# A change to a kernel

A Trainium2 kernel in raw Bass. Each change is traced through the code before it is run; then its result is given, and at the end why.

## The inputs

The reference program's inputs, by name, type and shape:

~~~text
L0_attn_x: float32 [16, 256, 128]
L0_attn_W_qkv: float32 [128, 384]
L0_attn_ln_gamma: float32 [8]
L0_attn_ln_beta: float32 [8]
L0_attn_W_proj: float32 [128, 128]
L0_attn_b_proj: float32 [128]
L0_ffn_Wqkv: float32 [6, 128, 3072]
L0_ffn_q_scale: float32 [6, 64]
L0_ffn_k_scale: float32 [6, 64]
L0_ffn_Wo: float32 [6, 1024, 128]
L0_ffn_ln_g: float32 [6, 128]
L0_ffn_ln_b: float32 [6, 128]
L0_ffn_W1: float32 [6, 128, 682]
L0_ffn_b1: float32 [6, 682]
L0_ffn_W2: float32 [6, 341, 128]
L0_ffn_b2: float32 [6, 128]
~~~

## The kernel

This version passes the check below. Parts that the changes do not touch are left out, as marked.

~~~python
import numpy as np
import concourse.bass as bass
from concourse import mybir
from contextlib import ExitStack
F32 = mybir.dt.float32
F32R = mybir.dt.float32r
I32 = mybir.dt.int32
ALU = mybir.AluOpType
ACT = mybir.ActivationFunctionType
AX = mybir.AxisListType
P = 128
SEQS, LEN, DM = 16, 256, 128
TOKENS = SEQS * LEN
BLOCKS = LEN // P
TILES = TOKENS // P
W1N, H1, DH1 = 64, 16, 8
DEPTH, HEADS, DH, WIN = 6, 16, 64, 32
INNER = HEADS * DH
PAIRS = HEADS // 2
UNIT = 512
KEYS = 2 * WIN
RING = 4
NBLOCKS = SEQS * BLOCKS
NORMS = 2 * HEADS + BLOCKS
QK_SCALE = 8.0
LN_EPS = 1e-5
HID = int(DM * 4 * 2 / 3)
HTILE = [(0, 128), (128, 128), (256, HID - 256)]
GROUP = 2 * LEN
DRAIN = 12
GROUPS = TOKENS // GROUP
NEG = 3.0e38
LN_IN_SCALE = 65536.0
HALF_LOG = 5.545177444479562
def consts():
    half = np.arange(0, DH, 2, dtype=np.float32)
    inv_freq = (np.float32(1.0) / np.float32(10000.0) ** (half / np.float32(DH))).astype(np.float32)
    t = np.arange(LEN, dtype=np.float32)
    freqs = (t[:, None] * inv_freq[None, :]).astype(np.float32)
    freqs = np.concatenate([freqs, freqs], -1)
    base = (half + np.float32(0.4 * DH)) / np.float32(1.4 * DH)
    power = (t - LEN // 2) / np.float32(WIN // 2)
    scale = (base[None, :].astype(np.float32) ** power[:, None]).astype(np.float32)
    scale = np.concatenate([scale, scale], -1)
    sign = np.concatenate([-np.ones(DH // 2), np.ones(DH // 2)]).astype(np.float32)
    cos, sin = np.cos(freqs), np.sin(freqs)
    rot = np.stack([QK_SCALE * cos * scale, QK_SCALE * sin * scale * sign,
                    cos / scale, sin / scale * sign]).astype(np.float32)
    rot = rot.reshape(4, BLOCKS, P, DH).transpose(2, 0, 1, 3).copy()
# ... lines 50 to 57 left out
def build(nc, x_in, w_first, wqkv, wo, qkscale, fw1, fw2, vectors, c_rot, c_small, out):
    ctx = ExitStack()
    with ctx:
        def sb(name, shape, dt=F32):
            return ctx.enter_context(nc.sbuf_tensor(name, shape, dt))
        def sem(name):
            return ctx.enter_context(nc.semaphore(name))
        X1 = sb("X1", [P, TILES, DM])
        xT = sb("xT", [P, TOKENS])
        rot = sb("rot", [P, 4, BLOCKS, DH])
        MW = BLOCKS * 2 * KEYS
# ... lines 69 to 89 left out
        qk = sb("qk", [P, 2, 2, INNER])
# ... lines 91 to 96 left out
        VA = sb("VA", [P, RING, INNER])
        VB = sb("VB", [P, RING, INNER])
# ... lines 99 to 102 left out
        PT = sb("PT", [P, PAIRS, P])
# ... lines 104 to 114 left out
        PA0, PA1, PB, PC = (ctx.enter_context(nc.psum_tensor(f"pair{i}", [P, 1024], F32)) for i in range(4))
        banks = [x[:, k * 512:(k + 1) * 512] for x in (PA0, PA1, PB, PC) for k in range(2)]
        STEP = {
            "q_done": 1, "k_done": 1, "v_done": 1, "squared": 2, "rotated": 2, "summed": 2, "guarded": 1, "ln_done": 1,
            "seeded": 1, "newton": 3, "normed": 1, "added": 2, "scaled": 2, "qkT_done": 2, "qkT_kept": 2, "s_done": 1,
            "maxed": 1, "masked": 1, "shifted": 1, "exp_done": 1, "rows_summed": 1, "inverted": 1, "weighed": 1, "pT_done": 1,
            "pT_kept": 1, "av_done": 1, "o_kept": 1, "y_done": 1, "x_updated": 1, "v_kept": 1,
        }
        PER_SEQ = {
            "xs_hi": 2, "xs_ready": 2, "turned": 1, "measured": 1, "averaged": 1, "centred": 1, "varied": 1, "xn_done": 1,
            "turned_back": 1, "x_kept": 1, "low_done": 1, "w1_done": 3, "gelu_done": 3, "gated": 3, "w2_done": 1, "x_done": 1,
        }
        LOADS = ("wq_loaded", "qks_loaded", "wo_loaded", "fw1_loaded", "w2_loaded", "g_loaded", "b1_loaded", "b2_loaded")
        PARTS = ("wq_high", "wq_low_q", "wq_low_k", "wq_low_v", "tabled", "w1_high", "w1_ready")
        ONCE = ("w_loaded", "c_loaded", "rot_loaded", "x_in0", "x_in1", "x_in2", "x_in3", "w_summed", "w_meant", "w_centred", "v_zeroed", "v_cleared")
        FIRST = {
            "a_stats": 1, "a_aggr": 1, "a_xn": 1, "a_xT_done": 1, "a_xT_kept": 1, "a_qkv_done": 1, "a_squared": 1, "a_v_kept": 2,
            "a_summed": 1, "a_eps": 2, "a_ln": 1, "a_seed": 1, "a_newton": 3, "a_normed": 1, "a_biased": 1, "a_qkn": 1,
            "a_qkT_done": 1, "a_q_kept": 1, "a_k_kept": 1, "a_spread": 1, "a_scored": 1, "a_maxed": 1, "a_shifted": 1,
            "a_exp": 1, "a_pT_done": 1, "a_pT_kept": 1, "a_pv_done": 1, "a_inverse": 1, "a_divided": 1, "a_oT_done": 1,
            "a_oT_kept": 1, "a_y_done": 1, "a_resid": 1, "a_stats2": 1, "a_aggr2": 1, "a_z": 1, "a_zT_done": 1, "a_zT_kept": 1,
        }
        S = {n: sem(n) for n in (*STEP, *PER_SEQ, *LOADS, *PARTS, *ONCE, *FIRST, "xf0", "xf1", "vb0", "vb1", "vb2", "vb3", "phase",
                                 "stored", "opened", "o_copied", "o_t", "o_sum", "zeroed",
                                 "cleared", "waited")}
        def apart(e):
            e.sem_inc(S["waited"], 1)
        def give_ahead(e):
            for n in ("o_t", "o_sum"):
                e.sem_inc(S[n], 1)
            e.sem_inc(S["phase"], PHASE_AHEAD)
            e.sem_inc(S["x_done"], SEQS)
        ENGINES = 4
        PHASE_AHEAD = ENGINES + 1
        def meet(e, number):
            e.drain().then_inc(S["phase"], 1)
            e.wait_ge(S["phase"], number * ENGINES + PHASE_AHEAD)
            apart(e)
        block = ctx.enter_context(nc.Block())
        w_qkv = w1_raw[:, 0:3 * P]
        w_proj = w1_raw[:, 3 * P:4 * P]
        bias_out = w1_raw[:, 4 * P:5 * P]
        gamma, beta = w1_raw[:, 5 * P:5 * P + 1], w1_raw[:, 5 * P + 1:5 * P + 2]
        flat = lambda x: (x.rearrange("p a b c -> p (a b c)") if len(x.shape) == 4
                          else x.rearrange("p a b -> p (a b)"))
        vec_half = sb("vec_half", [P, 1])
        def bc(ap, n, inner):
            return ap.rearrange("p (n o) -> p n o", o=1).broadcast_to([P, n, inner])
        def rep(ap, n, inner):
            return ap.rearrange("p (o d) -> p o d", o=1).broadcast_to([P, n, inner])
        def h3(ap, d):
            return ap.rearrange("p (n d) -> p n d", d=d)
        V_ = nc.vector
        T_ = nc.tensor
        A_ = nc.scalar
        G_ = nc.gpsimd
        def mm(out, lhsT, rhs, start=True, stop=True, **k):
            return T_.matmul(out, lhsT, rhs, start=start, stop=stop, **k)
        def tr(out, in_, idn=None):
            return T_.transpose(out, in_, ident if idn is None else idn)
        HALF1 = H1 // 2
        WIDE1 = H1 * W1N
        NV = DH1 + 1
        NN = 2 * H1 + 2
        V_RING = 6
# ... lines 180 to 198 left out
        B_S, B_PT, B_IN, B_OUT = PB, PA1, banks[6], banks[7]
# ... lines 200 to 202 left out
        def qkv_b(i):
            return banks[i % 2]
        def nth(name, i, k=None):
            return FIRST[name] * i + (FIRST[name] if k is None else k)
        def tile(i):
            return 0 <= i < TILES
        def norm(s):
            return 0 <= s < TILES + 8
        def first_stage(e, step):
            for s in range(-1, TILES + 9):
                step(e, s)
        def prepare(dve):
            V_.memset(st[:, 0:336], 1.0)
            V_.memset(v1[:, :, :, :], 0.0).then_inc(S["v_zeroed"], 1)
            dve.wait_ge(S["v_zeroed"], 1)
            ones = v1[:, :, :, :].rearrange("p r w (n d) -> p r w n d", d=2 * NV)
            for r in range(V_RING):
                V_.memset(ones[0:W1N, r, :, :, DH1], 1.0)
                last = V_.memset(ones[W1N:P, r, :, :, NV + DH1], 1.0)
            last.then_inc(S["v_cleared"], 1)
            dve.wait_ge(S["w_loaded"], 16)
            V_.tensor_reduce(w_mean, h3(w_qkv[:, 0:2 * P], DH1), axis=AX.X, op=ALU.add).then_inc(S["w_summed"], 1)
            dve.wait_ge(S["w_summed"], 1)
            V_.tensor_scalar(w_mean, w_mean, 1.0 / DH1, None, ALU.mult).then_inc(S["w_meant"], 1)
            dve.wait_ge(S["w_meant"], 1)
            V_.tensor_tensor(h3(wc, DH1), h3(w_qkv[:, 0:2 * P], DH1), bc(w_mean, 2 * H1, DH1), ALU.subtract).then_inc(S["w_centred"], 1)
            dve.wait_ge(S["v_cleared"], 1)
        def first_dve(e, s):
            i = s - 7
            if tile(i):
                e.wait_ge(S["a_biased"], nth("a_biased", i))
                e.wait_ge(S["a_y_done"], nth("a_y_done", i))
                if tile(i + 1):
                    e.wait_ge(S["a_pv_done"], nth("a_pv_done", i + 1))
                V_.tensor_tensor(X1[:, i, :], y_b, X1[:, i, :], ALU.add).then_inc(S["a_resid"], 1)
            if norm(s - 1):
                e.wait_ge(S["a_eps"], nth("a_eps", s - 1))
            i = s - 2
            if tile(i):
                e.wait_ge(S["a_squared"], nth("a_squared", i))
                V_.tensor_reduce(ss1, h3(sq1, DH1), axis=AX.X, op=ALU.add).then_inc(S["a_summed"], 1)
            i = s - 7
            if tile(i):
                e.wait_ge(S["a_resid"], nth("a_resid", i))
                if tile(i - 1):
                    e.wait_ge(S["a_aggr2"], nth("a_aggr2", i - 1))
                V_.bn_stats(st6b, X1[:, i, :]).then_inc(S["a_stats2"], 1)
                e.wait_ge(S["a_stats2"], nth("a_stats2", i))
                if tile(i - 2):
# ... lines 252 to 254 left out
            if tile(i):
                e.wait_ge(S["a_scored"], nth("a_scored", i))
                if tile(i - 1):
                    e.wait_ge(S["a_shifted"], nth("a_shifted", i - 1))
                V_.tensor_reduce(mx1, h3(B_S[:, :], W1N), axis=AX.X, op=ALU.max).then_inc(S["a_maxed"], 1)
            i = s - 6
            if tile(i):
# ... lines 262 to 266 left out
                if tile(i - 1):
                    e.wait_ge(S["a_oT_done"], nth("a_oT_done", i - 1))
                V_.tensor_tensor(h3(o1, DH1), o_b[:, :, 0:DH1], bc(rden1, H1, DH1), ALU.mult).then_inc(S["a_divided"], 1)
            i = s - 4
            if tile(i):
# ... lines 272 to 277 left out
            if tile(i):
                if i % 8 == 0:
                    e.wait_ge(S[f"x_in{i // 8}"], 16)
                if tile(i - 1):
                    e.wait_ge(S["a_aggr"], nth("a_aggr", i - 1))
                V_.bn_stats(st6, X1[:, i, :]).then_inc(S["a_stats"], 1)
                e.wait_ge(S["a_stats"], nth("a_stats", i))
                if tile(i - 2):
# ... lines 286 to 308 left out
        def first_pool(e, s):
            if norm(s):
# ... lines 311 to 316 left out
                if norm(s - 1):
                    e.wait_ge(S["a_normed"], nth("a_normed", s - 1))
                G_.tensor_scalar(var1[:, 0:2 * H1], ss1, LN_EPS, None, ALU.add).then_inc(S["a_eps"], 1)
                G_.tensor_scalar(var1[:, 2 * H1:NN], mv1[:, s % 2, :, 1], LN_EPS, None, ALU.add).then_inc(S["a_eps"], 1)
            i = s - 1
            if tile(i):
                e.wait_ge(S["a_xn"], nth("a_xn", i))
                G_.tensor_tensor(X1[:, i, :], X1[:, i, :], bias_out, ALU.add).then_inc(S["a_biased"], 1)
            if norm(s):
                e.wait_ge(S["a_seed"], nth("a_seed", s))
# ... lines 327 to 329 left out
                e.wait_ge(S["a_newton"], nth("a_newton", s, 2))
                G_.tensor_scalar(nt1, nt1, -0.5, 1.5, ALU.mult, ALU.add).then_inc(S["a_newton"], 1)
                e.wait_ge(S["a_newton"], nth("a_newton", s, 3))
                if tile(s - 2):
# ... lines 334 to 353 left out
        def first_act(e, s):
            i = s - 1
            if tile(i):
                e.wait_ge(S["a_xT_done"], nth("a_xT_done", i))
                if tile(i - 2):
                    e.wait_ge(S["a_qkv_done"], nth("a_qkv_done", i - 2))
                A_.activation(xnT[:, i % 2, :], xnT_b, ACT.Copy).then_inc(S["a_xT_kept"], 1)
            if norm(s):
                e.wait_ge(S["a_eps"], nth("a_eps", s))
# ... lines 363 to 370 left out
            if tile(i):
                e.wait_ge(S["a_pT_done"], nth("a_pT_done", i))
                if tile(i - 1):
                    e.wait_ge(S["a_pv_done"], nth("a_pv_done", i - 1))
                A_.activation(pT1, B_PT[:, :], ACT.Copy).then_inc(S["a_pT_kept"], 1)
            i = s - 3
            if tile(i):
# ... lines 378 to 385 left out
            if tile(i):
                e.wait_ge(S["a_oT_done"], nth("a_oT_done", i))
                if tile(i - 1):
                    e.wait_ge(S["a_y_done"], nth("a_y_done", i - 1))
                A_.activation(oT1, oT_b, ACT.Copy).then_inc(S["a_oT_kept"], 1)
            i = s - 4
            if tile(i):
# ... lines 393 to 395 left out
            if tile(i):
# ... lines 397 to 402 left out
                for odd in range(2):
                    rows = slice(odd * W1N, (odd + 1) * W1N)
                    new = qkv_b(i)[rows, 2 * P:4 * P].rearrange("p (w n h d) -> p w n h d", w=2, h=2, d=DH1)[:, :, :, odd, :]
                    to = v1[rows, i % V_RING, :, :].rearrange("p w (n h d) -> p w n h d", h=2, d=NV)[:, :, :, odd, 0:DH1]
                    A_.activation(to, new, ACT.Copy).then_inc(S["a_v_kept"], 1)
            i = s - 9
            if tile(i):
                e.wait_ge(S["a_zT_done"], nth("a_zT_done", i))
                A_.activation(xT[:, i * P:(i + 1) * P], zT_b, ACT.Copy).then_inc(S["a_zT_kept"], 1)
            if 3 <= s < 6:
                e.wait_ge(S["wq_loaded"], 16)
                round_projection(s - 3)
        def first_pe(e, s):
# ... lines 416 to 428 left out
            if tile(i):
# ... lines 430 to 432 left out
                if tile(s - 4):
                    e.wait_ge(S["a_q_kept"], nth("a_q_kept", s - 4))
                tr(xnT_b, xn[:, i % 2, :]).then_inc(S["a_xT_done"], 1)
            i = s - 5
            if tile(i):
# ... lines 438 to 444 left out
            if tile(i):
# ... lines 446 to 452 left out
                tr(qkT_b[:, 0:P], qkn[:, i % 2, 0:P])
                tr(qkT_b[:, P:2 * P], qkn[:, i % 2, P:2 * P]).then_inc(S["a_qkT_done"], 1)
            i = s - 6
            if tile(i):
                e.wait_ge(S["a_divided"], nth("a_divided", i))
                if tile(i - 1):
                    e.wait_ge(S["a_resid"], nth("a_resid", i - 1))
                    e.wait_ge(S["a_oT_kept"], nth("a_oT_kept", i - 1))
                tr(oT_b, o1).then_inc(S["a_oT_done"], 1)
            i = s - 1
            if tile(i):
# ... lines 464 to 474 left out
            if tile(i):
# ... lines 476 to 478 left out
                elif tile(i - 1):
                    e.wait_ge(S["a_zT_kept"], nth("a_zT_kept", i - 1))
                tr(zT_b, z1[:, i % 2, :]).then_inc(S["a_zT_done"], 1)
            i = s - 6
            if tile(i):
# ... lines 484 to 499 left out
            def __init__(self, e, turn, last=False):
                self.e, self.turn, self.last, self.known = e, turn, last, {}
            def at(self, t):
                self.t = t
                return self
            def times(self, n):
                if isinstance(self.turn, int):
                    return self.turn * n
                if n not in self.known:
                    self.known[n] = self.e.snap(self.turn * n)
                return self.known[n]
            def has(self, back):
                return 0 <= self.t - back and not (self.last and self.t - back >= NBLOCKS)
            def seq(self, ago):
                q, rest = divmod(self.t - ago, BLOCKS)
                return None if rest or q < 0 or (self.last and q >= SEQS) else q
            def norms(self, back):
                return 0 <= self.t - back and not (self.last and self.t - back > NBLOCKS + 4)
            def columns(self, back):
                at = (self.t - back) % NBLOCKS * P
                return slice(at, at + P)
        def tokens(q):
            at = q % SEQS * LEN
            return slice(at, at + LEN)
        def blocks(pl, name, back, k):
            per = STEP[name]
            return pl.times(NBLOCKS * per) + ((pl.t - back) * per + k)
        def seqs(pl, name, q, k):
            per = PER_SEQ[name]
            return pl.times(SEQS * per) + (q * per + k)
        def layers(pl, per, ahead, k):
            return pl.times(per) + (ahead * per + k)
        def shifted_rows(pl, back):
            per = 16 * (2 if (pl.t - back) % BLOCKS else 1)
            return pl.times(NBLOCKS // RING * per) + ((pl.t - back) // RING + 1) * per
        def steps(e, step):
            pl = Place(e, 0)
            for t in range(DRAIN):
                step(e, pl.at(t))
            with e.Fori(0, DEPTH - 1) as i:
                pl = Place(e, i)
                for t in range(DRAIN, DRAIN + NBLOCKS):
                    step(e, pl.at(t))
            pl = Place(e, DEPTH - 1, True)
            for t in range(DRAIN, DRAIN + NBLOCKS):
                step(e, pl.at(t))
        def project(pair, high, low, first):
            for u in range(2):
                cols = slice(first + u * UNIT, first + (u + 1) * UNIT)
                out = pair[:, u * UNIT:(u + 1) * UNIT]
                mm(out, high, wq_h[:, cols], True, False)
                mm(out, low, wq_h[:, cols], False, False)
                last = mm(out, high, wq_l[:, cols], False, True)
            return last
        def projections(t):
            return (PA0, PA1) if t % 2 == 0 else (PA1, PA0)
        SLOT = BLOCKS * P
        def feed_banks(t):
            other = projections(t)[1]
            return other[:, 0:UNIT], other[:, UNIT:2 * UNIT], PC[:, UNIT:2 * UNIT]
        def step_pe(e, pl):
            t, b, then = pl.t, pl.t % BLOCKS, (pl.t - 1) % 2
            one, other = projections(t)
            bank0, bank1, bank2 = feed_banks(t)
            fresh = t % NBLOCKS == 0
            if pl.has(0):
                if b == 0:
                    e.wait_ge(S["xs_ready"], seqs(pl, "xs_ready", t // BLOCKS, 2))
                s = (t // BLOCKS) % 2
                high, low = (x[:, s, b * P:(b + 1) * P] for x in (xs_h, xs_l))
                if pl.has(1):
                    e.wait_ge(S["rotated"], blocks(pl, "rotated", 1, 2))
                if pl.seq(11) is not None:
                    e.wait_ge(S["gated"], seqs(pl, "gated", pl.seq(11), 2))
                if pl.seq(12) is not None:
                    e.wait_ge(S["x_done"], seqs(pl, "x_done", SEQS + pl.seq(12), 1))
                if pl.seq(10) is not None:
                    e.wait_ge(S["x_kept"], seqs(pl, "x_kept", pl.seq(10), 1))
                if fresh:
                    e.wait_ge(S["wq_low_q"], layers(pl, 1, t // NBLOCKS, 1))
                project(one, high, low, 0).then_inc(S["q_done"], 1)
            if pl.has(3):
                e.wait_ge(S["weighed"], blocks(pl, "weighed", 3, 1))
                if pl.has(4):
                    e.wait_ge(S["x_updated"], blocks(pl, "x_updated", 4, 1))
                if pl.seq(11) is not None:
                    e.wait_ge(S["gated"], seqs(pl, "gated", pl.seq(11), 3))
                if pl.seq(6) is not None:
                    e.wait_ge(S["centred"], seqs(pl, "centred", pl.seq(6), 1))
                for a in range(PAIRS):
                    last = tr(PC[:, a * P:(a + 1) * P], Sx[:, then, a, :, :].rearrange("p w k -> p (w k)"))
                last.then_inc(S["pT_done"], 1)
            if pl.has(0):
                if pl.has(1):
                    e.wait_ge(S["v_kept"], blocks(pl, "v_kept", 1, 1))
                if fresh:
                    e.wait_ge(S["wq_low_k"], layers(pl, 1, t // NBLOCKS, 1))
# ... lines 597 to 629 left out
            if pl.has(0):
                e.wait_ge(S["rotated"], blocks(pl, "rotated", 0, 1))
                if fresh:
                    e.wait_ge(S["wq_low_v"], layers(pl, 1, t // NBLOCKS, 1))
                project(one, high, low, 2 * INNER).then_inc(S["v_done"], 1)
            q = pl.seq(10)
            if q is not None:
                e.wait_ge(S["low_done"], seqs(pl, "low_done", q, 1))
                if pl.has(0):
                    e.wait_ge(S["rotated"], blocks(pl, "rotated", 0, 2))
                elif q:
                    e.wait_ge(S["gated"], seqs(pl, "gated", q - 1, 3))
                if q % SEQS == 0:
                    e.wait_ge(S["w1_ready"], layers(pl, 1, q // SEQS, 1))
                for c, (lo, size) in enumerate(HTILE):
                    bank = (bank0, bank1, bank2)[c]
# ... lines 646 to 649 left out
                            e.wait_ge(S["centred"], seqs(pl, "centred", pl.seq(6), 1))
                    for k in (1, 0):
                        at = slice(k * HID + lo, k * HID + lo + size)
                        to = bank[0:size, (1 - k) * LEN:(2 - k) * LEN]
                        mm(to, w1_h[:, at], f_h[:, :], True, False)
                        mm(to, w1_l[:, at], f_h[:, :], False, False)
                        last = mm(to, w1_h[:, at], f_l[:, :], False, True)
                    last.then_inc(S["w1_done"], 1)
            q = pl.seq(5)
            if q is not None:
                e.wait_ge(S[f"xf{q % 2}"], pl.times(SEQS // 2 * 32) + (q // 2 + 1) * 32)
                if pl.has(1):
                    e.wait_ge(S["qkT_kept"], blocks(pl, "qkT_kept", 1, 2))
                elif pl.seq(11) is not None:
                    e.wait_ge(S["gated"], seqs(pl, "gated", pl.seq(11), 3))
                for h in range(BLOCKS):
                    last = tr(bank2[:, h * P:(h + 1) * P], xf[:, q % 2, h * P:(h + 1) * P])
                last.then_inc(S["turned"], 1)
            q = pl.seq(11)
            if q is not None:
                e.wait_ge(S["gated"], seqs(pl, "gated", q, 3))
                if pl.has(0):
                    e.wait_ge(S["rotated"], blocks(pl, "rotated", 0, 2))
                elif q:
                    e.wait_ge(S["x_done"], seqs(pl, "x_done", SEQS + q - 1, 1))
                if q % SEQS == 0:
                    e.wait_ge(S["w2_loaded"], layers(pl, 16, q // SEQS, 16))
                for c, (lo, size) in enumerate(HTILE):
                    last = mm(bank0[:, 0:LEN], w2_sb[0:size, c, :], hid[0:size, c, :], c == 0, c == 2)
                last.then_inc(S["w2_done"], 1)
            q = pl.seq(9)
            if q is not None:
                e.wait_ge(S["xn_done"], seqs(pl, "xn_done", q, 1))
                if pl.has(0):
                    e.wait_ge(S["rotated"], blocks(pl, "rotated", 0, 2))
                elif q:
                    e.wait_ge(S["x_kept"], seqs(pl, "x_kept", q - 1, 1))
                for h in range(BLOCKS):
                    last = tr(bank1[:, h * P:(h + 1) * P], f_xn[:, h, :])
                last.then_inc(S["turned_back"], 1)
            if pl.has(1):
                bb = (t - 1) % BLOCKS
                if t == 1:
                    for u in range(2):
                        last = mm(PB[:, u * UNIT:(u + 1) * UNIT], xs_h[:, 0, 0:P], wq_h[:, 0:UNIT])
                    last.then_inc(S["opened"], 1)
                e.wait_ge(S["masked"], blocks(pl, "masked", 1, 1))
                e.wait_ge(S["qkT_kept"], blocks(pl, "qkT_kept", 1, 2))
# ... lines 698 to 717 left out
        def step_act(e, pl):
# ... lines 719 to 730 left out
            if pl.has(3):
                e.wait_ge(S["pT_done"], blocks(pl, "pT_done", 3, 1))
                A_.activation(PT[:, :, :].rearrange("p a q -> p (a q)"), PC[:, :], ACT.Copy).then_inc(S["pT_kept"], 1)
            if pl.has(0):
                e.wait_ge(S["k_done"], blocks(pl, "k_done", 0, 1))
# ... lines 736 to 750 left out
            if pl.has(3):
                e.wait_ge(S["av_done"], blocks(pl, "av_done", 3, 1))
                A_.activation(oT[:, :, :].rearrange("p a (h q) -> p h a q", h=2),
                              PB[:, :].rearrange("p (h a q) -> p h a q", h=2, a=PAIRS), ACT.Copy).then_inc(S["o_kept"], 1)
            if pl.has(1):
                e.wait_ge(S["qkT_done"], blocks(pl, "qkT_done", 1, 2))
                bb = (t - 1) % BLOCKS
                A_.activation(kT[:, :, WIN + bb * P:WIN + (bb + 1) * P], h3(PC[:, :], P), ACT.Copy).then_inc(S["qkT_kept"], 1)
            if pl.has(0):
                e.wait_ge(S["v_done"], blocks(pl, "v_done", 0, 1))
                if pl.has(4):
                    e.wait_ge(S["av_done"], blocks(pl, "av_done", 4, 1))
                if pl.has(3):
                    e.wait_ge(S[f"vb{(r + 1) % RING}"], shifted_rows(pl, 3))
                A_.activation(VA[:, r, :], one[:, :], ACT.Copy).then_inc(S["v_kept"], 1)
            q = pl.seq(9)
            if q is not None:
# ... lines 768 to 771 left out
                if q % SEQS == 0:
                    e.wait_ge(S["g_loaded"], layers(pl, 16, q // SEQS, 16))
                A_.activation(f_x[:, :], bank1[:, 0:LEN], ACT.Identity, scale=vec_g[:, 0:1], bias=vec_g[:, 1:2])
                A_.activation(f_h[:, :], bank1[:, 0:LEN], ACT.Identity, scale=vec_g[:, 0:1],
                              bias=vec_g[:, 1:2]).then_inc(S["x_kept"], 1)
            q = pl.seq(10)
            if q is not None:
# ... lines 779 to 781 left out
                if q % SEQS == 0:
                    e.wait_ge(S["b1_loaded"], layers(pl, 16, q // SEQS, 16))
                for c, (lo, size) in enumerate(HTILE):
                    e.wait_ge(S["w1_done"], seqs(pl, "w1_done", q, c + 1))
# ... lines 786 to 810 left out
            if not pl.last and t % NBLOCKS == 9:
                e.wait_ge(S["fw1_loaded"], layers(pl, 16, t // NBLOCKS, 16))
                if t >= NBLOCKS:
                    e.wait_ge(S["w1_done"], seqs(pl, "w1_done", SEQS - 1, 3))
                A_.activation(w1_h[:, :], w1_raw[:, :], ACT.Copy).then_inc(S["w1_high"], 1)
        def round_projections(e, pl, ahead):
            e.wait_ge(S["wq_loaded"], layers(pl, 16, ahead, 16))
            for k, done in enumerate(("q_done", "k_done", "v_done")):
                e.wait_ge(S[done], blocks(pl, done, 0, 1))
                round_projection(k)
        def round_projection(k):
            part = slice(k * INNER, (k + 1) * INNER)
            A_.activation(wq_h[:, part], wq_raw[:, part], ACT.Copy).then_inc(S["wq_high"], 1)
        def round_x(e, pl, q):
            e.wait_ge(S["x_done"], seqs(pl, "x_done", q, 1))
            at = q % SEQS * LEN
            A_.activation(xs_h[0:64, q % 2, :], xT[0:64, at:at + LEN], ACT.Copy).then_inc(S["xs_hi"], 1)
            A_.activation(xs_h[64:P, q % 2, 1:LEN], xT[64:P, at:at + LEN - 1], ACT.Copy).then_inc(S["xs_hi"], 1)
        def rest_of_x(e, pl, q):
            e.wait_ge(S["xs_hi"], seqs(pl, "xs_hi", q, 2))
            at = q % SEQS * LEN
            G_.tensor_tensor(xs_l[0:64, q % 2, :], xT[0:64, at:at + LEN], xs_h[0:64, q % 2, :].bitcast(F32),
                             ALU.subtract).then_inc(S["xs_ready"], 1)
            G_.tensor_tensor(xs_l[64:P, q % 2, 1:LEN], xT[64:P, at:at + LEN - 1],
                             xs_h[64:P, q % 2, 1:LEN].bitcast(F32), ALU.subtract).then_inc(S["xs_ready"], 1)
        def tables(e, pl, ahead, tensor_tensor):
            e.wait_ge(S["qks_loaded"], layers(pl, 16, ahead, 16))
            for i in range(2):
                swapped = (qks[:, i, :].rearrange("p (o a c) -> p o a c", o=1, a=2)[:, :, ::-1, :]
                           .broadcast_to([P, BLOCKS, 2, DH // 2]))
                tensor_tensor(tab[:, 2 * i, :, :], rot[:, 2 * i, :, :], rep(qks[:, i, :], BLOCKS, DH), ALU.mult)
                last = tensor_tensor(tab[:, 2 * i + 1, :, :].rearrange("p b (a c) -> p b a c", a=2),
                                     rot[:, 2 * i + 1, :, :].rearrange("p b (a c) -> p b a c", a=2), swapped, ALU.mult)
            last.then_inc(S["tabled"], 1)
        def rest_of_projection(e, pl, ahead, k, tensor_tensor):
            part = slice(k * INNER, (k + 1) * INNER)
            e.wait_ge(S["wq_high"], layers(pl, 3, ahead, k + 1))
            tensor_tensor(wq_l[:, part], wq_raw[:, part], wq_h[:, part].bitcast(F32),
                          ALU.subtract).then_inc(S["wq_low_" + "qkv"[k]], 1)
        def step_dve(e, pl):
# ... lines 851 to 854 left out
            def rotate(kind, source):
                V_.tensor_tensor(h3(qk[:, now, kind, :], DH), h3(source[:, :], DH), rep(tab[:, 2 * kind, b, :], HEADS, DH), ALU.mult)
                swapped = source[:, :].rearrange("p (h a c) -> p h a c", **halves)[:, :, ::-1, :]
                sines = (tab[:, 2 * kind + 1, b, :].rearrange("p (o a c) -> p o a c", o=1, a=2)
                         .broadcast_to([P, HEADS, 2, DH // 2]))
                V_.tensor_tensor(ts[:, kind, :].rearrange("p (h a c) -> p h a c", **halves), swapped, sines,
                                 ALU.mult).then_inc(S["rotated"], 1)
            def square_sums(kind):
                V_.tensor_reduce(ss[:, kind * HEADS:(kind + 1) * HEADS], h3(sq[:, kind, :], DH), axis=AX.X,
                                 op=ALU.add).then_inc(S["summed"], 1)
            def write_mask(back):
                if not pl.has(back):
                    return
                if pl.has(back + 2):
                    e.wait_ge(S["o_kept"], blocks(pl, "o_kept", back + 2, 1))
                elif not pl.has(back + 1):
                    e.wait_ge(S["opened"], 1)
                else:
                    e.wait_ge(S["shifted"], blocks(pl, "shifted", back + 1, 1))
                bb = (t - back) % BLOCKS
                V_.tensor_copy(h3(PB[:, :], P), rep(mask[:, bb * P:(bb + 1) * P], PAIRS, P)).then_inc(S["masked"], 1)
            if pl.has(2):
                e.wait_ge(S["s_done"], blocks(pl, "s_done", 2, 1))
                V_.tensor_reduce(mx[:, now, :], h3(PB[:, :], KEYS), axis=AX.X, op=ALU.max).then_inc(S["maxed"], 1)
                e.wait_ge(S["maxed"], blocks(pl, "maxed", 2, 1))
                if pl.has(4):
# ... lines 881 to 883 left out
            if pl.has(4):
                e.wait_ge(S["y_done"], blocks(pl, "y_done", 4, 1))
                V_.tensor_tensor(xT[:, pl.columns(4)], PC[:, 0:P], xT[:, pl.columns(4)], ALU.add).then_inc(S["x_updated"], 1)
            if pl.has(0):
                if t == 0:
# ... lines 889 to 901 left out
                rotate(1, other)
                write_mask(1)
                square_sums(1)
            else:
                write_mask(1)
            if pl.has(2):
                e.wait_ge(S["exp_done"], blocks(pl, "exp_done", 2, 1))
                V_.tensor_reduce(den[:, now, :], Sx[:, now, :, :, :].rearrange("p a w k -> p (a w) k"), axis=AX.X,
                                 op=ALU.add).then_inc(S["rows_summed"], 1)
                e.wait_ge(S["rows_summed"], blocks(pl, "rows_summed", 2, 1))
                V_.reciprocal(rden[:, now, :], den[:, now, :]).then_inc(S["inverted"], 1)
            q = pl.seq(11)
            if q is not None:
                e.wait_ge(S["w2_done"], seqs(pl, "w2_done", q, 1))
                if q % SEQS == 0:
                    e.wait_ge(S["b2_loaded"], layers(pl, 16, q // SEQS, 16))
                V_.scalar_tensor_tensor(xT[:, tokens(q)], bank0[:, 0:LEN], vec_b2[:, 0:1], xT[:, tokens(q)],
                                        ALU.add, ALU.add).then_inc(S["x_done"], 1)
            q = pl.seq(5)
            if q is not None:
                e.wait_ge(S["turned"], seqs(pl, "turned", q, 1))
                if q:
                    e.wait_ge(S["varied"], seqs(pl, "varied", q - 1, 1))
                if q > 1:
                    e.wait_ge(S["xn_done"], seqs(pl, "xn_done", q - 2, 1))
                apart(e)
                for h in range(BLOCKS):
                    last = V_.bn_stats(f_st[:, h, :], bank2[:, h * P:(h + 1) * P])
                last.then_inc(S["measured"], 1)
                e.wait_ge(S["measured"], seqs(pl, "measured", q, 1))
                apart(e)
                for h in range(BLOCKS):
                    last = V_.bn_aggr(f_mv[:, h, :], f_st[:, h, :])
                last.then_inc(S["averaged"], 1)
                e.wait_ge(S["averaged"], seqs(pl, "averaged", q, 1))
                for h in range(BLOCKS):
                    last = V_.tensor_scalar(f_tok[:, q % 2, h, :], bank2[:, h * P:(h + 1) * P], f_mv[:, h, 0:1], None,
# ... lines 939 to 941 left out
            if q is not None:
                for c, (lo, size) in enumerate(HTILE):
                    e.wait_ge(S["gelu_done"], seqs(pl, "gelu_done", q, c + 1))
                    V_.scalar_tensor_tensor(hid[0:size, c, :], (bank0, bank1, bank2)[c][0:size, LEN:2 * LEN],
                                            vec_b1[0:size, c:c + 1], hid[0:size, c, :], ALU.add, ALU.mult).then_inc(S["gated"], 1)
            if not pl.last and t == NBLOCKS - 1:
                for k in range(2):
                    rest_of_projection(e, pl, 1, k, V_.tensor_tensor)
                tables(e, pl, 1, V_.tensor_tensor)
        def step_pool(e, pl):
# ... lines 952 to 962 left out
            if q is not None:
                if q % SEQS == 0:
                    e.wait_ge(S["w1_high"], layers(pl, 1, q // SEQS, 1))
                    G_.tensor_tensor(w1_l[:, :], w1_raw[:, :], w1_h[:, :].bitcast(F32), ALU.subtract).then_inc(S["w1_ready"], 1)
                e.wait_ge(S["x_kept"], seqs(pl, "x_kept", q, 1))
# ... lines 968 to 975 left out
            if pl.has(0):
                for kind in range(2):
                    e.wait_ge(S["rotated"], blocks(pl, "rotated", 0, kind + 1))
                    G_.tensor_tensor(qk[:, now, kind, :], qk[:, now, kind, :], ts[:, kind, :], ALU.add).then_inc(S["added"], 1)
            if pl.norms(0):
                if pl.has(0):
# ... lines 982 to 990 left out
            if pl.norms(0):
# ... lines 992 to 996 left out
                apart(e)
                G_.tensor_scalar(rnt[:, :], rnt[:, :], -0.5, 1.5, ALU.mult, ALU.add).then_inc(S["newton"], 1)
                e.wait_ge(S["newton"], blocks(pl, "newton", 0, 3))
                if pl.has(2):
# ... lines 1001 to 1004 left out
        def step_sp(sp, pl):
# ... lines 1006 to 1021 left out
            if not pl.last and t == NBLOCKS + 8:
                sp.wait_ge(S["x_kept"], seqs(pl, "x_kept", SEQS - 1, 1))
                apart(sp)
                sp.dma_start(vec_g[:, :], vectors[turn + 1, :, 0:2]).then_inc(S["g_loaded"], 16)
            if not pl.last and t == NBLOCKS + 9:
                sp.wait_ge(S["gated"], seqs(pl, "gated", SEQS - 1, 3))
                apart(sp)
                sp.dma_start(vec_b1[:, :], vectors[turn + 1, :, 2:8]).then_inc(S["b1_loaded"], 16)
            if not pl.last and t == NBLOCKS + 10:
                sp.wait_ge(S["x_done"], seqs(pl, "x_done", 2 * SEQS - 1, 1))
                apart(sp)
                sp.dma_start(w2_sb[:, :, :].rearrange("p a b -> p (a b)"), fw2[turn + 1, :, :]).then_inc(S["w2_loaded"], 16)
                sp.dma_start(vec_b2[:, :], vectors[turn + 1, :, 8:10]).then_inc(S["b2_loaded"], 16)
            q = pl.seq(5)
            if q is not None:
# ... lines 1037 to 1039 left out
                if q > 1:
                    sp.wait_ge(S["turned"], seqs(pl, "turned", q - 2, 1))
                    apart(sp)
                sp.dma_start(xf[0:64, q % 2, :], xT[0:64, at:at + LEN]).then_inc(S[f"xf{q % 2}"], 16)
                sp.dma_start(xf[64:P, q % 2, 1:LEN], xT[64:P, at:at + LEN - 1]).then_inc(S[f"xf{q % 2}"], 16)
            if pl.has(0):
                shift_values(sp, pl)
        def shift_values(sp, pl):
            r, b = pl.t % RING, pl.t % BLOCKS
            done = S[f"vb{r}"]
            sp.wait_ge(S["v_kept"], blocks(pl, "v_kept", 0, 1))
            apart(sp)
            if pl.has(4):
                sp.wait_ge(S["av_done"], blocks(pl, "av_done", 4, 1))
                apart(sp)
            sp.dma_start(VB[WIN:P, r, :], VA[0:P - WIN, r, :]).then_inc(done, 16)
            if b == 1:
                sp.dma_start(VB[0:WIN, r, :], VA[P - WIN:P, r - 1, :]).then_inc(done, 16)
        FT1 = banks[0:2]
        NT = GROUP // P
        area = flat(qk[:, :, :, :]).rearrange("p (n c) -> p n c", c=GROUP)
        o_in = area[:, 0, :]
        def finish(e, who):
            with e.Fori(0, GROUPS) as i:
                if who == "act":
                    e.wait_ge(S["o_t"], i + 1)
                    A_.activation(o_in, xT[:, bass.ds(i * GROUP, GROUP)], ACT.Copy).then_inc(S["o_copied"], 1)
                if who == "pe":
                    e.wait_ge(S["o_copied"], i + 1)
                    e.wait_ge(S["o_sum"], i + 1)
                    for t in range(NT):
                        last = tr(FT1[0][:, t * P:(t + 1) * P], o_in[:, t * P:(t + 1) * P])
                    last.then_inc(S["o_t"], 1)
                if who == "dve":
                    e.wait_ge(S["o_t"], i + 2)
                    V_.tensor_tensor(X1[:, bass.ds(i * NT, NT), :], X1[:, bass.ds(i * NT, NT), :],
                                     h3(FT1[0][:, :], P), ALU.add).then_inc(S["o_sum"], 1)
        def clear(dve):
            V_.memset(kT[:, :, 0:WIN], 0.0)
            V_.memset(qT[:, :, :, :], 0.0)
            for r in range(0, RING, BLOCKS):
                V_.memset(VB[0:WIN, r, :], 0.0)
            for x in (xs_h, xs_l):
                V_.memset(x[64:P, :, 0:1].bitcast(F32), 0.0)
            V_.memset(xf[64:P, :, 0:1], 0.0)
            V_.memset(ss[:, :], 1.0).then_inc(S["cleared"], 1)
        @block.sync
        def _(sp):
            tiles_in = x_in.rearrange("(t p) d -> p t d", p=P)
            sp.dma_start(X1[:, 0:8, :], tiles_in[:, 0:8, :]).then_inc(S["x_in0"], 16)
            sp.dma_start(w1_raw[:, 0:w_first.shape[1]], w_first).then_inc(S["w_loaded"], 16)
            sp.dma_start(small[:, :], c_small).then_inc(S["c_loaded"], 16)
            sp.dma_start(X1[:, 8:16, :], tiles_in[:, 8:16, :]).then_inc(S["x_in1"], 16)
            sp.dma_start(X1[:, 16:24, :], tiles_in[:, 16:24, :]).then_inc(S["x_in2"], 16)
            sp.dma_start(X1[:, 24:32, :], tiles_in[:, 24:32, :]).then_inc(S["x_in3"], 16)
            sp.dma_start(rot[:, :, :, :].rearrange("p a b c -> p (a b c)"), c_rot).then_inc(S["rot_loaded"], 16)
            sp.dma_start(wq_raw[:, :], wqkv[0, :, :]).then_inc(S["wq_loaded"], 16)
            sp.dma_start(qks[:, :, :].rearrange("p a b -> p (a b)"), qkscale[0, :, :]).then_inc(S["qks_loaded"], 16)
            sp.dma_start(wo_sb[:, :, :].rearrange("p a b -> p (a b)"), wo[0, :, :]).then_inc(S["wo_loaded"], 16)
            sp.dma_start(w2_sb[:, :, :].rearrange("p a b -> p (a b)"), fw2[0, :, :]).then_inc(S["w2_loaded"], 16)
            sp.dma_start(vec_g[:, :], vectors[0, :, 0:2]).then_inc(S["g_loaded"], 16)
            sp.dma_start(vec_b1[:, :], vectors[0, :, 2:8]).then_inc(S["b1_loaded"], 16)
            sp.dma_start(vec_b2[:, :], vectors[0, :, 8:10]).then_inc(S["b2_loaded"], 16)
            sp.wait_ge(S["cleared"], 1)
            sp.dma_start(w1_raw[:, :], fw1[0, :, :]).then_inc(S["fw1_loaded"], 16)
            steps(sp, step_sp)
            o = out.rearrange("(t p) d -> p t d", p=P)
            for i in range(GROUPS):
                sp.wait_ge(S["o_sum"], i + 2)
                sp.dma_start(o[:, i * NT:(i + 1) * NT, :], X1[:, i * NT:(i + 1) * NT, :]).then_inc(S["stored"], 16)
            sp.wait_ge(S["stored"], 16 * GROUPS)
        @block.gpsimd
        def _(pool):
            give_ahead(pool)
            G_.memset(eps[:, :], LN_EPS)
            G_.memset(vec_half[:, :], HALF_LOG).then_inc(S["zeroed"], 1)
            first = Place(pool, 0).at(0)
            pool.wait_ge(S["w_loaded"], 16)
            pool.wait_ge(S["c_loaded"], 16)
            first_stage(pool, first_pool)
            meet(pool, 1)
            pool.wait_ge(S["cleared"], 1)
            rest_of_x(pool, first, 0)
            steps(pool, step_pool)
            meet(pool, 2)
        @block.scalar
        def _(act):
            act.wait_ge(S["zeroed"], 1)
            A_.preload_act_table_set("natural_log_exp_and_others")
            first = Place(act, 0).at(0)
            act.wait_ge(S["w_loaded"], 16)
            act.wait_ge(S["v_cleared"], 1)
            first_stage(act, first_act)
            meet(act, 1)
            act.wait_ge(S["cleared"], 1)
            for q in range(2):
                round_x(act, first, q)
            steps(act, step_act)
            meet(act, 2)
            finish(act, "act")
        @block.vector
        def _(dve):
            prepare(dve)
            first_stage(dve, first_dve)
            meet(dve, 1)
            clear(dve)
            steps(dve, step_dve)
            meet(dve, 2)
            finish(dve, "dve")
        @block.tensor
        def _(pe):
            pe.wait_ge(S["c_loaded"], 16)
            pe.wait_ge(S["w_centred"], 1)
            first_stage(pe, first_pe)
            meet(pe, 1)
            pe.wait_ge(S["cleared"], 1)
            steps(pe, step_pe)
            meet(pe, 2)
            finish(pe, "pe")
def kernel(L0_attn_x, L0_attn_W_qkv, L0_attn_ln_gamma, L0_attn_ln_beta, L0_attn_W_proj, L0_attn_b_proj, L0_ffn_Wqkv,
           L0_ffn_q_scale, L0_ffn_k_scale, L0_ffn_Wo, L0_ffn_ln_g, L0_ffn_ln_b, L0_ffn_W1, L0_ffn_b1, L0_ffn_W2,
           L0_ffn_b2):
    import concourse.bacc as bacc
    from concourse.bass_utils import run_bass_kernel_spmd
    a = lambda x: np.ascontiguousarray(x)
    wide = lambda x: np.broadcast_to(a(x)[None, :], (P, x.shape[0]))
    first = np.concatenate([a(L0_attn_W_qkv), a(L0_attn_W_proj), wide(L0_attn_b_proj),
                            np.tile(a(L0_attn_ln_gamma), H1)[:, None], np.tile(a(L0_attn_ln_beta), H1)[:, None]], 1)
    scales = np.stack([a(L0_ffn_q_scale), a(L0_ffn_k_scale)], 1).reshape(DEPTH, 1, 2 * DH)
    w2 = np.zeros((DEPTH, 3 * P, DM), np.float32)
    w2[:, :HID] = a(L0_ffn_W2)
    vectors = np.zeros((DEPTH, P, 10), np.float32)
    vectors[:, :, 0], vectors[:, :, 1], vectors[:, :, 8] = a(L0_ffn_ln_g), a(L0_ffn_ln_b), a(L0_ffn_b2)
    for k in range(2):
        for j, (lo, size) in enumerate(HTILE):
            vectors[:, :size, 2 + 3 * k + j] = a(L0_ffn_b1)[:, k * HID + lo:k * HID + lo + size]
    c_rot, c_small = consts()
    w = a(L0_ffn_Wqkv)
    arrays = {
        "x_in": a(L0_attn_x).reshape(TOKENS, DM),
        "w_first": first,
        "wqkv": w,
        "wo": a(L0_ffn_Wo).reshape(DEPTH, PAIRS, P, DM).transpose(0, 2, 1, 3).reshape(DEPTH, P, PAIRS * DM),
        "qkscale": np.broadcast_to(scales, (DEPTH, P, 2 * DH)),
        "fw1": a(L0_ffn_W1),
        "fw2": w2.reshape(DEPTH, 3, P, DM).transpose(0, 2, 1, 3).reshape(DEPTH, P, 3 * DM),
        "vectors": vectors,
        "c_rot": c_rot,
        "c_small": c_small,
    }
    arrays = {k: np.ascontiguousarray(v) for k, v in arrays.items()}
    nc = bacc.Bacc("TRN2", target_bir_lowering=False, num_devices=1)
    args = [nc.dram_tensor(k, v.shape, mybir.dt.from_np(v.dtype), kind="ExternalInput").ap() for k, v in arrays.items()]
    out = nc.dram_tensor("out", (TOKENS, DM), F32, kind="ExternalOutput").ap()
    build(nc, *args, out)
    r = run_bass_kernel_spmd(nc, [arrays], core_ids=[0])
    return r.results[0]["out"].reshape(SEQS, LEN, DM)
~~~

## The check

Each version is built for the chip and then run in the instruction-level simulator with its race detector on. The run must end, and the outputs must be finite and agree with the reference within bounds. A version can fail by a data race, a semaphore race, a deadlock, NaN or inf, wrong values, a read of memory that it has not written, or a refusal by the build. The simulator fills memory that was never written with NaN and refuses most reads of bytes that still belong to an earlier tile.

## Change 1, to the kernel above

~~~diff
--- before.py
+++ after.py
@@ -26,9 +26,7 @@
 LN_EPS = 1e-5
 HID = int(DM * 4 * 2 / 3)
 HTILE = [(0, 128), (128, 128), (256, HID - 256)]
-GROUP = 2 * LEN
 DRAIN = 12
-GROUPS = TOKENS // GROUP
 NEG = 3.0e38
 LN_IN_SCALE = 65536.0
 HALF_LOG = 5.545177444479562
@@ -135,13 +133,11 @@
             "a_oT_kept": 1, "a_y_done": 1, "a_resid": 1, "a_stats2": 1, "a_aggr2": 1, "a_z": 1, "a_zT_done": 1, "a_zT_kept": 1,
         }
         S = {n: sem(n) for n in (*STEP, *PER_SEQ, *LOADS, *PARTS, *ONCE, *FIRST, "xf0", "xf1", "vb0", "vb1", "vb2", "vb3", "phase",
-                                 "stored", "opened", "o_copied", "o_t", "o_sum", "zeroed",
+                                 "stored", "opened", "o_t", "o_sum", "zeroed",
                                  "cleared", "waited")}
         def apart(e):
             e.sem_inc(S["waited"], 1)
         def give_ahead(e):
-            for n in ("o_t", "o_sum"):
-                e.sem_inc(S[n], 1)
             e.sem_inc(S["phase"], PHASE_AHEAD)
             e.sem_inc(S["x_done"], SEQS)
         ENGINES = 4
@@ -575,6 +571,8 @@
                     e.wait_ge(S["x_done"], seqs(pl, "x_done", SEQS + pl.seq(12), 1))
                 if pl.seq(10) is not None:
                     e.wait_ge(S["x_kept"], seqs(pl, "x_kept", pl.seq(10), 1))
+                if pl.last and pl.seq(14) is not None:
+                    e.wait_ge(S["o_sum"], pl.seq(14) + 1)
                 if fresh:
                     e.wait_ge(S["wq_low_q"], layers(pl, 1, t // NBLOCKS, 1))
                 project(one, high, low, 0).then_inc(S["q_done"], 1)
@@ -665,6 +663,16 @@
                 for h in range(BLOCKS):
                     last = tr(bank2[:, h * P:(h + 1) * P], xf[:, q % 2, h * P:(h + 1) * P])
                 last.then_inc(S["turned"], 1)
+            q = pl.seq(13)
+            if pl.last and q is not None:
+                e.wait_ge(S["x_done"], seqs(pl, "x_done", SEQS + q, 1))
+                if pl.has(0):
+                    e.wait_ge(S["rotated"], blocks(pl, "rotated", 0, 2))
+                elif q:
+                    e.wait_ge(S["o_sum"], q)
+                for h in range(BLOCKS):
+                    last = tr(bank0[:, LEN + h * P:LEN + (h + 1) * P], xT[:, q * LEN + h * P:q * LEN + (h + 1) * P])
+                last.then_inc(S["o_t"], 1)
             q = pl.seq(11)
             if q is not None:
                 e.wait_ge(S["gated"], seqs(pl, "gated", q, 3))
@@ -917,6 +925,11 @@
                     e.wait_ge(S["b2_loaded"], layers(pl, 16, q // SEQS, 16))
                 V_.scalar_tensor_tensor(xT[:, tokens(q)], bank0[:, 0:LEN], vec_b2[:, 0:1], xT[:, tokens(q)],
                                         ALU.add, ALU.add).then_inc(S["x_done"], 1)
+            q = pl.seq(13)
+            if pl.last and q is not None:
+                e.wait_ge(S["o_t"], q + 1)
+                new = X1[:, q * BLOCKS:(q + 1) * BLOCKS, :]
+                V_.tensor_tensor(new, new, h3(bank0[:, LEN:2 * LEN], P), ALU.add).then_inc(S["o_sum"], 1)
             q = pl.seq(5)
             if q is not None:
                 e.wait_ge(S["turned"], seqs(pl, "turned", q, 1))
@@ -1055,25 +1068,6 @@
             sp.dma_start(VB[WIN:P, r, :], VA[0:P - WIN, r, :]).then_inc(done, 16)
             if b == 1:
                 sp.dma_start(VB[0:WIN, r, :], VA[P - WIN:P, r - 1, :]).then_inc(done, 16)
-        FT1 = banks[0:2]
-        NT = GROUP // P
-        area = flat(qk[:, :, :, :]).rearrange("p (n c) -> p n c", c=GROUP)
-        o_in = area[:, 0, :]
-        def finish(e, who):
-            with e.Fori(0, GROUPS) as i:
-                if who == "act":
-                    e.wait_ge(S["o_t"], i + 1)
-                    A_.activation(o_in, xT[:, bass.ds(i * GROUP, GROUP)], ACT.Copy).then_inc(S["o_copied"], 1)
-                if who == "pe":
-                    e.wait_ge(S["o_copied"], i + 1)
-                    e.wait_ge(S["o_sum"], i + 1)
-                    for t in range(NT):
-                        last = tr(FT1[0][:, t * P:(t + 1) * P], o_in[:, t * P:(t + 1) * P])
-                    last.then_inc(S["o_t"], 1)
-                if who == "dve":
-                    e.wait_ge(S["o_t"], i + 2)
-                    V_.tensor_tensor(X1[:, bass.ds(i * NT, NT), :], X1[:, bass.ds(i * NT, NT), :],
-                                     h3(FT1[0][:, :], P), ALU.add).then_inc(S["o_sum"], 1)
         def clear(dve):
             V_.memset(kT[:, :, 0:WIN], 0.0)
             V_.memset(qT[:, :, :, :], 0.0)
@@ -1104,10 +1098,10 @@
             sp.dma_start(w1_raw[:, :], fw1[0, :, :]).then_inc(S["fw1_loaded"], 16)
             steps(sp, step_sp)
             o = out.rearrange("(t p) d -> p t d", p=P)
-            for i in range(GROUPS):
-                sp.wait_ge(S["o_sum"], i + 2)
-                sp.dma_start(o[:, i * NT:(i + 1) * NT, :], X1[:, i * NT:(i + 1) * NT, :]).then_inc(S["stored"], 16)
-            sp.wait_ge(S["stored"], 16 * GROUPS)
+            for q in range(SEQS):
+                sp.wait_ge(S["o_sum"], q + 1)
+                sp.dma_start(o[:, q * BLOCKS:(q + 1) * BLOCKS, :], X1[:, q * BLOCKS:(q + 1) * BLOCKS, :]).then_inc(S["stored"], 16)
+            sp.wait_ge(S["stored"], 16 * SEQS)
         @block.gpsimd
         def _(pool):
             give_ahead(pool)
@@ -1121,7 +1115,6 @@
             pool.wait_ge(S["cleared"], 1)
             rest_of_x(pool, first, 0)
             steps(pool, step_pool)
-            meet(pool, 2)
         @block.scalar
         def _(act):
             act.wait_ge(S["zeroed"], 1)
@@ -1135,8 +1128,6 @@
             for q in range(2):
                 round_x(act, first, q)
             steps(act, step_act)
-            meet(act, 2)
-            finish(act, "act")
         @block.vector
         def _(dve):
             prepare(dve)
@@ -1144,8 +1135,6 @@
             meet(dve, 1)
             clear(dve)
             steps(dve, step_dve)
-            meet(dve, 2)
-            finish(dve, "dve")
         @block.tensor
         def _(pe):
             pe.wait_ge(S["c_loaded"], 16)
@@ -1154,8 +1143,6 @@
             meet(pe, 1)
             pe.wait_ge(S["cleared"], 1)
             steps(pe, step_pe)
-            meet(pe, 2)
-            finish(pe, "pe")
 def kernel(L0_attn_x, L0_attn_W_qkv, L0_attn_ln_gamma, L0_attn_ln_beta, L0_attn_W_proj, L0_attn_b_proj, L0_ffn_Wqkv,
            L0_ffn_q_scale, L0_ffn_k_scale, L0_ffn_Wo, L0_ffn_ln_g, L0_ffn_ln_b, L0_ffn_W1, L0_ffn_b1, L0_ffn_W2,
            L0_ffn_b2):
~~~

### Trace

1. The hunks, in order.
 - Constants: `GROUP` and `GROUPS` go.
 - Semaphores: `o_copied` goes, and `give_ahead` stops raising `o_t` and `o_sum` by 1. `phase` and `x_done` keep their head starts.
 - `step_pe`, top: in the last layer, a wait on `o_sum` for `pl.seq(14)` before the q projection.
 - `step_pe`, after `turned`: for `pl.seq(13)`, two transposes of `xT` into `bank0[:, LEN:2*LEN]`, raising `o_t`.
 - `step_dve`, after `x_done`: an add of that half bank into `X1`, raising `o_sum`.
 - `finish`, `FT1`, `NT`, `area`, `o_in` go.
 - SP: 16 stores of two tiles each, replacing 8 of four.
 - `meet(…, 2)` and `finish` leave all four engines.

2. Does every sequence get a trip? `steps` runs the last place over t = 12..43. `seq(13)` needs t-13 even and below 32: t=13 gives q=0, t=27 gives q=7, t=43 gives q=15. `seq(13)` at t=12 is negative, so None. Sixteen trips match `SEQS`, and tiles 2q, 2q+1 cover 0..31.

3. Is `xT` final when transposed? PE waits `seqs(pl, "x_done", SEQS + q, 1)` = 80 + 16 + q + 1 = 97 + q. The count is 16 from `give_ahead`, 80 from five full layers, and then one per q. For q=0 of the last layer, DVE raises it at t=43 of loop turn 4, where `seq(11)` gives 16; the value becomes 97. For q=15, DVE at t=41 makes 112 = 97 + 15. The other write, `x_updated`, touches blocks 2q and 2q+1 at t=2q+4 and 2q+5, before that sequence's feed-forward. Later trips touch later columns. The transpose reads finished bytes.

4. Which bank is it? The trip has t odd, so `projections(t)` is (PA1, PA0) and `bank0` is PA0[:, 0:512]; the transposes fill columns 256..511. At odd t the same bank holds the k projection (whole bank) and w2 in columns 0..255. The w1 groups and their gelu and gated readers run at even t, on PA1 and PC. So the parties are k, the new transposes, w2, and the q and v projections of the next even step.

5. Transposes after k at t<32: PE waits `rotated` for (0, 2), which DVE raises in `rotate(1, other)` after reading PA0. ACT's squaring lines and DVE's lead-up to the rotation are left out, so their order is not visible here. What is visible is that w2 in this same bank, and the bank1 transposes of `seq(9)`, have that same `rotated` wait as their release from the k projection; w2's extra `gated` belongs to step t-1. The new write therefore needs no earlier reader that w2 did not already need. Any link between squaring and rotation is not printed.

6. Could DVE read the upper half while PE writes w2 in the lower half? The Trainium skill's PSUM page says that a TensorE write and a VectorE read in one bank and quadrant collide even on disjoint columns. PE's order is transposes, then w2 for `seq(11)` = q+1. On DVE, the `seq(11)` block stands first and waits `w2_done` for q+1; the new add comes after it in the queue. So at t=13 the add waits behind w2 of q=1, and at t=41 behind w2 of q=15. At t=43 `seq(11)` is None and PE issues no w2. Neither overlap is possible.

7. Does w2's `start` harm the transposed data? c == 0 starts a group in the same bank. On that same page, a first matmul clears the written bits of the bank but leaves the bytes it does not write. Nothing accumulates into columns 256..511 afterwards. The w1 code already starts its k=0 group after its k=1 group in one bank and both halves are then read. The data stays.

8. What overwrites PA0 before the add? At t=14+2q with t<32, the q projection has one=PA0, and waits `o_sum` ≥ q+1 first: t=14 waits 1, t=30 waits 9. That covers the following v and the k of t=31 too. The add of q=9 at t=31 is followed by t=32, which has no projection; its w1 uses PA1 and PC. At t=33, q=10, `pl.has(0)` is false, so `elif q` waits `o_sum` ≥ 10, which is the add of q=9. At t=43 it waits 15, the add of q=14. Each w2 at t≥33 stands behind that step's transposes.

9. Could the drain transposes meet a DVE read of the lower half? At t=33 the last w2 reader was x_done of q=10, from DVE's step 31, and the transpose waits for exactly 97+10. At t=35 it waits 97+11, made in step 33. Closed by the `x_done` wait.

10. Deadlock: at step 14+2q PE already waits x_done of `seq(12)` = q+1, made by DVE at step 13+2q. The add follows it immediately and waits `o_t` ≥ q+1, which PE raised earlier in step 13+2q, before w2. Its own `x_done` wait reaches back to step 11+2q. All waits point to earlier work, so there is no cycle. SP waits on `o_sum` only after all its steps, and nobody in the steps waits on `stored`.

11. Semaphore values: `o_t` is raised by PE only, to 16; `o_sum` by DVE only, to 16. With the head start removed, `q + 1` on DVE, on PE and on SP is the matching count, and `elif q: wait o_sum q` is the previous add. `stored` reaches 16*16 and only the full total is waited. `meet(e, 1)` needs 4+5=9, supplied by the four engines plus `PHASE_AHEAD`; removing the second meeting leaves that untouched.

12. Removed waits: the second `meet` separated the layers from `finish`, whose scratch was `qk`. That scratch is gone, and the new code reads `xT` directly. `X1` was last written in the first stage by DVE and Pool; `meet(dve, 1)` drains and orders both before the adds. SP reads each pair of tiles after its `o_sum`. Kernel end: SP waits all stores.

13. Legality: the transposes take fp32 `xT` with `ident`, as `xf` does; each output is 128 columns inside one bank. The add has one PSUM and one SBUF input, shapes [128, 2, 128] on both, and writes `X1` in place with the same pattern. `bank0` is already a name in `step_dve`. The turn is an integer in the last place, so every wait value is a constant. The removed names have no printed user left.

14. Weighing: the riskiest new access is DVE's read of PA0's upper half next to w2 and the following q projection. The first is closed by `w2_done` earlier in DVE's queue, the second by `o_sum` at `seq(14)` and by `elif q` in the drain. The only residue is the unprinted squaring order, which w2 shares. The forecast is a pass.

Verdict before the run: it passes the check (chance of passing: 90 in 100).

### Result

The version passed the check. It also gave the right result on a Trainium2 chip.

## Why change 1 passed

A near version deadlocked:

~~~text
DeadlockException: Deadlock detected!
simulate(): machine quiescent with 13 timeline(s) still parked — deadlock:
  Core 0: DVE waits for PE, PE waits for DVE.
  The program has branches, so an instruction said to be still to come may never run.
  Core 0: DVE is stuck at I-11892 (TensorScalarPtr, kernel.py:927): w2_done (Sem144) is 91 and must be >= 92. PE I-25947 (Matmult, kernel.py:168) would add 1, but comes 5 instructions after I-25941, where PE is stuck; 4 more instructions would add to it.
[cut]
~~~

From that version to this one:

~~~diff
--- before.py
+++ after.py
@@ -671,5 +671,4 @@
                 elif q:
                     e.wait_ge(S["o_sum"], q)
-                    e.wait_ge(S["x_done"], seqs(pl, "x_done", min(SEQS + q + 1, 2 * SEQS - 1), 1))
                 for h in range(BLOCKS):
                     last = tr(bank0[:, LEN + h * P:LEN + (h + 1) * P], xT[:, q * LEN + h * P:q * LEN + (h + 1) * P])
~~~

The likeliest place to break is the drain, where `pl.has(0)` is false and the transposes of q=10 at t=33 write the upper half of `bank0` while older users of that bank may still be reading. By the Trainium skill's PSUM page, a TensorE write and a VectorE read of one bank and quadrant collide even in disjoint columns.

Two code lines cover this. `seqs(pl, "x_done", SEQS + q, 1)` waits for 107, which DVE raises after reading the w2 result of q=10. `e.wait_ge(S["o_sum"], q)` waits for the add of q=9. No w2 of q=11 exists yet, since PE issues it after these transposes, and DVE's add of q=10 queues behind `w2_done` of q=11.

The near version also waited `x_done` for q+1: 80 + 16 + 11 + 1 = 108. DVE raises 108 only after `w2_done` reaches 80 + 11 + 1 = 92, which PE issues after the waiting transposes. The message shows that cycle: DVE is stuck at `w2_done` 91, needing 92, and that increment comes 5 instructions after PE's stop. The cut message does not name PE's semaphore, but the extra wait is the only line that differs and the version without it passes, so that wait is where PE stands. The four further increments match q=12 to 15.

The trace in hindsight. The forecast was right. Steps 6, 8 and 9 decided it: w2 before the add on DVE, `o_sum` in the drain, and `x_done` at 97+10. One claim is too wide. Step 10's "At step 14+2q PE already waits x_done" is true only under `pl.has(0)`, so for t=14 to 30, q=0 to 8; from t=32 no such wait runs, and a drain wait for q+1 one step earlier, at step 13+2q before PE's own w2, is what hung the near version. Its next sentences, PE's transposes before w2 and the `x_done` wait two steps back, still close the drain.

Step 1's last item is loose: Pool lost only `meet(pool, 2)`, since it never ran `finish`. Step 5 left the squaring order open, and step 10's "nobody in the steps waits on `stored`" covers partly unprinted steps. The simulator and chip runs found no fault there.

To carry over. When work is slotted into a software pipeline's last layer, take each added wait at its first drain trip and check that its increment does not depend on an instruction the waiting engine issues later in the same step. Check also that the shared PSUM bank's older readers are still covered once the steady-state waits stop.
